# A change to a kernel

A Trainium2 kernel in raw Bass. Each change is traced through the code before it is run; then its result is given, and at the end why.

## The kernel

This version passes the check below. Parts that the changes do not touch are left out, as marked.

~~~python
import concourse.bass as bass
from concourse import mybir
from contextlib import ExitStack
def kernel_body(
    nc: bass.Bass,
    x: bass.AP,
    norm_w: bass.AP,
    in_proj_w: bass.AP,
    conv_w: bass.AP,
    conv_b: bass.AP,
    A_log: bass.AP,
    D: bass.AP,
# ... lines 13 to 24 left out
):
# ... lines 26 to 29 left out
    B, L, DM = x.shape
    H = A_log.shape[0]
    DI = out_proj_w.shape[1]
    HD = DI // H
    TAPS = conv_w.shape[1]
    E, S, _ = slot_embeds.shape
    HID = w1.shape[2]
    P = 128
    CT = DI // P
    NT = L // P
    SL = E * S
    MT = SL // P
    HC = HID // P
    BP = 2
    TP = BP * NT
    W = BP * L
# ... lines 46 to 54 left out
    with ctx:
        def sb(name, shape, dt=fp32):
            return ctx.enter_context(nc.sbuf_tensor(name, shape, dt))
        per_pass = {}
        def sem(name, count=1):
            per_pass[name] = count
            return name, [ctx.enter_context(nc.semaphore(f"{name}_{j}")) for j in range(2)]
        def wait(eng, s, j, it, k=None):
            name, sems = s
            n = per_pass[name]
            eng.wait_ge(sems[j], it * n + (n if k is None else k))
        def wait_before(eng, s, j, it):
            name, sems = s
            if it:
                eng.wait_ge(sems[j], it * per_pass[name])
# ... lines 70 to 81 left out
        wo_nat = as_loaded[:, (ROW_BLOCKS + 6 + MT) * P:(ROW_BLOCKS + 6 + MT + CT) * P]
        se_sq = as_loaded[:, (ROW_BLOCKS + 6 + MT + CT) * P:(ROW_BLOCKS + 7 + MT + CT) * P]
        spare = as_loaded[:, (ROW_BLOCKS + 7 + MT + CT) * P:(ROW_BLOCKS + 7 + MT + 2 * CT + 2 * BP * CT) * P]
        spare = spare.rearrange("p (n k d) -> p n k d", k=CT, d=P)
        diag_d = spare[:, 0, :, :]
        wo_gated = [spare[:, 1 + BP * j:1 + BP * (j + 1), :, :] for j in range(2)]
        dt_nat = sb("dt_nat", [H, P])
        winT = sb("winT", [P, ROWS])
        woT = sb("woT", [P, CT, P])
# ... lines 91 to 93 left out
        convw = sb("convw", [P, CT, TAPS])
        d_col = sb("d_col", [P, CT])
# ... lines 96 to 101 left out
        RNW = RCB + CT
# ... lines 103 to 117 left out
        combT = sb("combT", [P, B, MT, L])
# ... lines 119 to 121 left out
        bst = two("bst", [P, TP, 6])
# ... lines 123 to 126 left out
        basis = two("basis", [P, TP, P])
        mods_bc = two("mods_bc", [P, BP, 5, P])
        xntok = two("xntok", [P, TP, P])
        xnT = two("xnT", [P, W])
        zsT = two("zsT", [P, CT, W])
        xcT = two("xcT", [P, CT, W])
        xhT = two("xhT", [P, CT, W])
# ... lines 134 to 139 left out
        gm = two("gm", [P, BP, 3, P])
# ... lines 141 to 143 left out
        rshift = two("rshift", [P, NT], bf16)
        cshift = two("cshift", [P, MT], bf16)
        rcs = two("rcs", [P, MT])
        lt_sb = [t[:, 0:NT, :] for t in seg_e]
        e_disp = [t[:, 0:NT, :] for t in seg_m]
        dtx = [t[:, :, :].rearrange("p k t -> p (k t)").rearrange("p (t c) -> p t c", t=TP) for t in xcT]
        xn2T = CTr
        slots = [t[:, :].rearrange("p (m d) -> p m d", m=MT) for t in BT]
        bank = [ctx.enter_context(nc.psum_tensor(f"bank{i}", [P, 512], fp32)) for i in range(8)]
        s_c, s_vec, s_wmod, s_wmod_b, s_w, s_dt, s_wo, s_se, s_small = [
            ctx.enter_context(nc.semaphore(n))
            for n in ("s_c", "s_vec", "s_wmod", "s_wmod_b", "s_w", "s_dt", "s_wo", "s_se", "s_small")]
        s_pool = ctx.enter_context(nc.semaphore("s_pool"))
        s_pe0 = ctx.enter_context(nc.semaphore("s_pe0"))
        s_dve0 = ctx.enter_context(nc.semaphore("s_dve0"))
        s_act0 = ctx.enter_context(nc.semaphore("s_act0"))
        s_ready = ctx.enter_context(nc.semaphore("s_ready"))
        s_mod = ctx.enter_context(nc.semaphore("s_mod"))
        s_eo_ones = ctx.enter_context(nc.semaphore("s_eo_ones"))
        x_in = sem("x_in", 16)
        mods_in = sem("mods_in", 16 * BP)
        var_done = sem("var_done")
        root_done = sem("root_done", 2)
        h_done = sem("h_done")
        ms_done = sem("ms_done")
        basis_done = sem("basis_done", 2)
        xn_done = sem("xn_done")
        xnT_ps = sem("xnT_ps")
        xnT_done = sem("xnT_done")
        pool_own = sem("pool_own", 17)
        proj_ps = sem("proj_ps", 5)
        z_ps = sem("z_ps", 2)
        nabs_done = sem("nabs_done")
        edt_done = sem("edt_done")
        rec_done = sem("rec_done")
        xbc_done = sem("xbc_done", 4)
        conv_done = sem("conv_done", 2)
        silu_done = sem("silu_done", 4)
        w_done = sem("w_done")
        cum_ps = sem("cum_ps")
        parts_done = sem("parts_done")
        parts_ps = sem("parts_ps")
        ksm_done = sem("ksm_done")
        rsm_in = sem("rsm_in", 16)
        g_ps = sem("g_ps", 2)
        g_done = sem("g_done", 2)
        xht_ps = sem("xht_ps", 2)
        dtx_done = sem("dtx_done", 2)
        seg_ps = sem("seg_ps", 6)
        seg_done = sem("seg_done", 6)
        m_done = sem("m_done", 6)
        y_ps = sem("y_ps", 2)
        yg_done = sem("yg_done", 2)
        o_ps = sem("o_ps", 2)
        var2_done = sem("var2_done", 2)
        var_root_done = sem("var_root_done", 2)
        h2_done = sem("h2_done", 2)
        ms2_done = sem("ms2_done", 2)
        ms_root_done = sem("ms_root_done", 2)
        xn2_done = sem("xn2_done", 2)
        xn2T_ps = sem("xn2T_ps", 2)
        xn2T_done = sem("xn2T_done", 2)
        lt_ps = sem("lt_ps", 4)
        lt_done = sem("lt_done", 4)
        rshift_done = sem("rshift_done", 2)
        ls_ps = sem("ls_ps", 4)
        cshift_done = sem("cshift_done", 2)
        shift_ps = sem("shift_ps", 8)
        disp_done = sem("disp_done", 4)
        comb_done = sem("comb_done", 4)
        slots_ps = sem("slots_ps", 4)
# ... lines 215 to 221 stand in the diff
        w2_sb = two("w2_sb", [P, HC, P])
        act_h = [zsT[0], zsT[1]], [xcT[0], xcT[1]]
        eoT = seg_e[0][:, 0:2, :].rearrange("p a (b e s) -> p (a b) e s", e=2, s=S)
        w1_in = sem("w1_in", 16)
        w2_in = sem("w2_in", 16)
        hid_ps = sem("hid_ps", HC)
        gelu_done = sem("gelu_done", HC)
        eoT_ps = sem("eoT_ps")
        eoT_done = sem("eoT_done")
        eo_ps = ctx.enter_context(nc.semaphore("eo_ps"))
        eo_done = ctx.enter_context(nc.semaphore("eo_done"))
        comb_out_ps = sem("comb_out_ps", NT)
        y_out = sem("y_out")
        y_sent = sem("y_sent", 16)
        rden_done = ctx.enter_context(nc.semaphore("rden_done"))
        rden = two("rden", [P, NT])
        mod_dram = nc.dram_tensor("mod_dram", (B, 6 * P), fp32, kind="Internal").ap()
        PASSES = B // (2 * BP)
        EARLY = B - BP
        VV, NABS, EDT, U, U2, PP, DTH, WD = range(8)
        U4 = NABS
        POOL_VAR1, POOL_MS1, POOL_DT, POOL_BASIS, POOL_VAR, POOL_MS = 1, 2, 2, 13, 14, 16
        N_VEC, N_SMALL = 16 * 6, 16 * (3 + H)
        POOL_IDENT, POOL_IDENT_B, POOL_ALL = 2, 12, 16
        POOL_SE = POOL_ALL + 2
        PE_C, PE_MOD, PE_W, PE_VEC, PE_ROWS, PE_WO, PE_SE = 1, (2, 5), 3, 4, 6, 7, 8
        DVE_C, DVE_CS, DVE_VEC, DVE_G, DVE_ROWS, DVE_GATED = 1, 3, 4, 5, 7, 11
        ACT_TANH = 1
        ACT_WIN = ACT_TANH + 2
        ACT_SE = ACT_WIN + MT
        ACT_SE_UNIT = ACT_SE + 1
        ACT_SMALL = ACT_SE_UNIT + 1
        ACT_WO = ACT_SMALL + 1
        ACT_SN = ACT_WO + 1
        ACT_RSM = ACT_SN + 1
        def pipeline(eng, visits, once=()):
            todo = sorted([(turns[j + 2 * it], n, j, it) for n, (turns, _) in enumerate(visits)
                           for it in range(PASSES) for j in range(2)]
                          + [(turn, n, None, None) for n, (turn, _) in enumerate(once)])
            for _, n, j, it in todo:
                if j is None:
                    once[n][1]()
                    continue
                visits[n][1](j, it)
        def of_batch(bi):
            return slice(bi * NT, (bi + 1) * NT)
        def tile_cols(t, n=P):
            return slice(t * n, t * n + n)
        block = ctx.enter_context(nc.Block())
        @block.sync
        def _(sp):
            x_v = x.rearrange("b (n p) d -> p (b n) d", p=P)
            out_v = out.rearrange("b (n p) d -> p (b n) d", p=P)
            def load_x(j, it):
                sp.dma_start(xin[j][:, :, :], x_v[:, bass.ds(it * 2 * TP + j * TP, TP), :]).then_inc(x_in[1][j], 16)
            sp.dma_start(c_nat[:, :], c).then_inc(s_c, 16)
            load_x(0, 0)
            sp.dma_start(w_nat[:, :, :],
                         in_proj_w[0:ROW_BLOCKS * P, :].rearrange("(n p) d -> p n d", p=P)).then_inc(s_w, 16)
            load_x(1, 0)
            sp.dma_start(wmod_sb[:, 2 * P:6 * P], wmod[:, 2 * P:6 * P]).then_inc(s_wmod_b, 16)
            sp.dma_start(convw[:, :, :], conv_w.rearrange("(c p) k -> p c k", p=P)).then_inc(s_small, 16)
            sp.dma_start(dtb_row[:, :],
                         dt_bias.rearrange("(o h) -> o h", o=1).broadcast_to((P, H))).then_inc(s_small, 16)
            sp.dma_start(expA_row[:, :],
                         A_log.rearrange("(o h) -> o h", o=1).broadcast_to((P, H))).then_inc(s_small, 16)
            for h in range(H):
                sp.dma_start(d_col[(h % 2) * HD:(h % 2 + 1) * HD, h // 2:h // 2 + 1],
                             D[h:h + 1].rearrange("(o h) -> o h", o=1).broadcast_to((HD, 1))).then_inc(s_small, 16)
            sp.dma_start(se_nat[:, :, :],
                         slot_embeds.rearrange("(n a) s d -> (a s) n d", a=P // S)).then_inc(s_se, 16)
            sp.dma_start(wo_nat[:, :], out_proj_w).then_inc(s_wo, 16)
            def load_mods(j, it):
                m0 = 2 if it == 0 else 0
                for bi in range(BP):
                    sp.dma_start(mods_bc[j][:, bi, m0:5, :].rearrange("p m d -> p (m d)"),
                                 mod_dram[bass.ds(it * 2 * BP + (j * BP + bi), 1), m0 * P:5 * P].broadcast_to((P, (5 - m0) * P))
# ... lines 299 to 334 left out
            for it in range(B // 2):
                for j in range(2):
                    wait(sp, y_out, j, it)
                    sp.dma_start(out_v[:, bass.ds((it * 2 + j) * NT, NT), :],
                                 x1tok[:, of_batch(it * 2 + j), :]).then_inc(y_sent[1][j], 16)
# ... lines 340 to 342 left out
        def _(pool):
# ... lines 344 to 357 left out
            nc.gpsimd.tensor_single_scalar(neg_ident[:, :], ident[:, :], -1.0, ALU.mult).then_inc(s_pool, 1)
            nc.gpsimd.affine_select(out=future[:, :], in_=future[:, :], compare_op=ALU.is_ge, fill=-1e30, base=0,
                                    pattern=[[1, P]], channel_multiplier=-1).then_inc(s_pool, 1)
            nc.gpsimd.tensor_tensor(blk[:, 0, :], ident[:, PART_ROW:PART_ROW + H],
                                    ident[:, PART_ROW + H:PART_ROW + 2 * H], ALU.add).then_inc(s_pool, 1)
            pool.wait_ge(s_pool, 15)
            nc.gpsimd.tensor_tensor(blk[:, 1, :], blk[:, 0, :],
                                    ident[:, PART_ROW + 2 * H:PART_ROW + 3 * H], ALU.add).then_inc(s_pool, 1)
# ... lines 366 to 370 left out
            def inverse_root(kind, done, at, ready, src, k, tiles):
                def visit(j, it):
                    wait(pool, done, j, it, k)
                    nc.gpsimd.tensor_scalar(root[j][:, tiles], src(j)[:, tiles],
                                            (LN_EPS, RMS_EPS, NORM_FLOOR ** 2 / DM)[kind], None,
                                            ALU.max if kind == 2 else ALU.add).then_inc(pool_own[1][j], 1)
                    wait(pool, pool_own, j, it, at)
                    nc.gpsimd.tensor_tensor(root[j][:, tiles], root[j][:, tiles], neg_half[:, tiles], ALU.pow
                                            ).then_inc(ready[1][j], 1)
                return visit
            def var_root(bi):
                return inverse_root(0, var2_done, POOL_VAR + bi, var_root_done, variances, bi + 1, of_batch(bi))
            def ms_root(bi):
                return inverse_root(2, ms2_done, POOL_MS + bi, ms_root_done, mean_squares, bi + 1, of_batch(bi))
            def add_basis(j, it):
                wait(pool, h_done, j, it)
                wait(pool, mods_in, j, it)
                for bi in range(BP):
                    t = slice(bi * NT, (bi + 1) * NT)
                    q = nc.gpsimd.tensor_tensor(basis[j][:, t, :], hh[j][:, t, :],
                                                mods_bc[j][:, bi, 2, :].unsqueeze(1).broadcast_to((P, NT, P)), ALU.mult)
                q.then_inc(pool_own[1][j], 1)
                wait(pool, pool_own, j, it, POOL_BASIS)
                nc.gpsimd.tensor_tensor(basis[j][:, :, :], basis[j][:, :, :], xin[j][:, :, :], ALU.add
# ... lines 395 to 397 left out
            def gate_weights(j, it):
# ... lines 399 to 401 left out
                for bi in range(BP):
                    q = nc.gpsimd.tensor_tensor(wo_gated[j][:, bi, :, :], woT[:, :, :],
                                                mods_bc[j][:, bi, 2, :].unsqueeze(1).broadcast_to((P, CT, P)), ALU.mult)
                q.then_inc(basis_done[1][j], 1)
            def softplus(j, it):
# ... lines 407 to 410 left out
                nc.gpsimd.tensor_tensor(d[:, U, :], d[:, U, :], d[:, EDT, :], ALU.mult).then_inc(pool_own[1][j], 1)
                wait(pool, pool_own, j, it, POOL_DT + 2)
                nc.gpsimd.tensor_tensor(d[:, U2, :], d[:, U, :], d[:, U, :], ALU.mult).then_inc(pool_own[1][j], 1)
                wait(pool, pool_own, j, it, POOL_DT + 3)
                nc.gpsimd.tensor_tensor(d[:, U4, :], d[:, U2, :], d[:, U2, :], ALU.mult)
                for k, to in ((0, DTH), (2, EDT), (4, PP)):
                    q = nc.gpsimd.tensor_scalar(d[:, to, :], d[:, U2, :], 2.0 * ATANH[k + 1], 2.0 * ATANH[k],
                                                ALU.mult, ALU.add)
                q.then_inc(pool_own[1][j], 1)
                wait(pool, pool_own, j, it, POOL_DT + 4)
                nc.gpsimd.tensor_tensor(d[:, PP, :], d[:, PP, :], d[:, U4, :], ALU.mult).then_inc(pool_own[1][j], 1)
                wait(pool, pool_own, j, it, POOL_DT + 5)
                nc.gpsimd.tensor_tensor(d[:, PP, :], d[:, PP, :], d[:, EDT, :], ALU.add).then_inc(pool_own[1][j], 1)
                wait(pool, pool_own, j, it, POOL_DT + 6)
                nc.gpsimd.tensor_tensor(d[:, PP, :], d[:, PP, :], d[:, U4, :], ALU.mult).then_inc(pool_own[1][j], 1)
                wait(pool, pool_own, j, it, POOL_DT + 7)
                nc.gpsimd.tensor_tensor(d[:, PP, :], d[:, PP, :], d[:, DTH, :], ALU.add).then_inc(pool_own[1][j], 1)
                wait(pool, pool_own, j, it, POOL_DT + 8)
                nc.gpsimd.tensor_tensor(d[:, PP, :], d[:, PP, :], d[:, U, :], ALU.mult).then_inc(pool_own[1][j], 1)
                wait(pool, pool_own, j, it, POOL_DT + 9)
                nc.gpsimd.tensor_tensor(d[:, DTH, :], d[:, PP, :], d[:, VV, :], ALU.add).then_inc(pool_own[1][j], 1)
# ... lines 432 to 434 left out
                nc.gpsimd.tensor_tensor(d[:, WD, :].rearrange("p (t h) -> p t h", h=H),
                                        d[:, DTH, :].rearrange("p (t h) -> p t h", h=H),
                                        expA_t[:, :].unsqueeze(1).broadcast_to((P, TP, H)), ALU.mult
# ... lines 438 to 448 left out
        def _(pe):
# ... lines 450 to 458 left out
            def first_mods(j):
                o = bank[5 + j][:, :].rearrange("p (b m d) -> p b m d", b=BP, m=2)
                for bi in range(BP):
                    b = j * BP + bi
                    nc.tensor.matmul(o[:, bi, :, :].rearrange("p m d -> p (m d)"), cs[:, b:b + 1].broadcast_to((P, P)),
                                     wmod_sb[:, 0:2 * P], start=bi == 0, stop=False, skip_group_check=True)
                nc.tensor.matmul(o[:, :, 1, :], one.broadcast_to((P, P)), one.unsqueeze(1).broadcast_to((P, BP, P)),
# ... lines 466 to 481 left out
            def t_wo():
                pe.wait_ge(s_dve0, DVE_ROWS)
                pe.wait_ge(s_wo, 16)
                for k in range(CT):
# ... lines 486 to 501 left out
            def t_xn2(bi):
                def visit(j, it):
                    wait(pe, xn2_done, j, it, bi + 1)
                    for n in range(NT):
                        q = nc.tensor.transpose(bank[4 * j + bi][:, L + n * P:L + (n + 1) * P],
# ... lines 507 to 522 left out
            def project2(j, it):
                wait(pe, nabs_done, j, it)
                mm(bank[4 * j + 3][:, :], winT[:, C0:C0 + P], xnT[j][:, :]).then_inc(proj_ps[1][j], 1)
                wait(pe, xbc_done, j, it, 3)
                mm(bank[4 * j + 2][:, :], winT[:, Z0:Z0 + P], xnT[j][:, :]).then_inc(z_ps[1][j], 1)
            def project3(j, it):
                wait(pe, xbc_done, j, it, 4)
                mm(bank[4 * j + 3][:, :], winT[:, Z0 + P:Z0 + 2 * P], xnT[j][:, :]).then_inc(z_ps[1][j], 1)
            def scores(j, it):
                wait(pe, xbc_done, j, it)
                for bi in range(BP):
                    wait(pe, conv_done, j, it, bi + 1)
                    o = bank[4 * j + bi]
                    t0 = bi * L
                    mm(o[:, 0:L], BT[j][:, t0:t0 + P], CTr[j][:, t0:t0 + L])
                    mm(o[:, L:L + P], BT[j][:, t0 + P:t0 + L], CTr[j][:, t0 + P:t0 + L]).then_inc(g_ps[1][j], 1)
            def running_sums(j, it):
# ... lines 540 to 543 left out
                w4 = dv[j][:, WD, :].rearrange("p (b n h) -> p b n h", b=BP, n=NT)
                o4 = o[:, 0:TP * H].rearrange("p (b n h) -> p b n h", b=BP, n=NT)
# ... lines 546 to 552 left out
            def t_xh(j, it):
                for bi in range(BP):
                    wait(pe, g_done, j, it, bi + 1)
                    wait(pe, silu_done, j, it, 4)
                    for n in range(NT):
                        for k in range(CT):
                            t = bi * NT + n
                            q = nc.tensor.transpose(bank[4 * j + bi][:, tile_cols(n * CT + k)],
                                                    xhT[j][:, k, tile_cols(t)], ident[:, :])
                    q.then_inc(xht_ps[1][j], 1)
            def segment(f):
                def visit(j, it):
# ... lines 565 to 573 left out
                    if g < 2:
                        mm(o[:, :], ksm[j][:, bi * L:bi * L + P],
                           rsm[j][:, 2 * g:2 * g + 2, bi * L:(bi + 1) * L], stop=False)
                        mm(o[:, :].rearrange("p (h t) -> p h t", h=2)[:, :, 0:P], ident_b[:, :],
                           future[:, :].unsqueeze(1).broadcast_to((P, 2, P)), start=False).then_inc(seg_ps[1][j], 1)
                    else:
                        mm(o[:, :], ksm[j][:, bi * L + P:bi * L + L],
                           rsm[j][:, :, bi * L + P:(bi + 1) * L], stop=False)
# ... lines 582 to 584 left out
            def y_of(bi):
                def visit(j, it):
# ... lines 587 to 589 left out
                    for k in range(CT):
                        nc.tensor.matmul(bank[4 * j + bi][:, k * L:(k + 1) * L], diag_d[:, k, :],
                                         xhT[j][:, k, bi * L:(bi + 1) * L], start=k == 0, stop=False,
                                         skip_group_check=True)
                    wait(pe, m_done, j, it, 3 * bi + 3)
                    for g in range(NT):
                        for h in range(H):
                            o = bank[4 * j + bi][(h % 2) * HD:(h % 2 + 1) * HD, (h // 2) * L:(h // 2 + 1) * L]
                            if g == 0:
                                s = seg_m[j][:, h // 2, (h % 2) * L:(h % 2 + 1) * L]
                            else:
                                o, s = o[:, P:L], seg_m[j][:, 2, tile_cols(h)]
# ... lines 602 to 605 left out
            def project_out(bi):
                def visit(j, it):
                    wait(pe, yg_done, j, it, bi + 1)
                    wait(pe, basis_done, j, it)
                    for n in range(NT):
                        t = bi * NT + n
                        for k in range(CT):
                            q = mm(bank[4 * j + bi][:, tile_cols(n)], xhT[j][:, k, tile_cols(t)], wo_gated[j][:, bi, k, :],
                                   start=k == 0, stop=k == CT - 1)
# ... lines 615 to 631 left out
            def t_logits(bi):
                def visit(j, it):
# ... lines 634 to 638 left out
                    for m in range(MT):
                        o = by_slot(j, bi, m // 2)
                        for n in range(NT):
                            at = (m % 2) * L + n * P
# ... lines 643 to 648 left out
            def shifts(bi):
                def visit(j, it):
# ... lines 651 to 658 left out
                    for m2 in range(2):
                        for n in range(NT):
                            q = nc.tensor.matmul(by_slot(j, bi, m2)[:, :].rearrange("p (m t) -> p m t", m=2)[:, :, tile_cols(n)],
# ... lines 662 to 767 left out
        def _(act):
# ... lines 769 to 774 left out
            vecs = [
                (RB1, E * HC, b1.rearrange("e (c p) -> (e c) p", p=P)),
                (RB2, E, b2),
                (RCB, CT, conv_b.rearrange("(c p) -> c p", p=P)),
# ... lines 779 to 782 left out
            for r0, n, src in vecs:
                act.dma_start(vec_nat[r0:r0 + n, :], src).then_inc(s_vec, 16)
# ... lines 785 to 805 left out
            def copy_wo():
                act.wait_ge(s_pe0, PE_WO)
                A(woT[:, :, :], bank[7][:, 0:CT * P].rearrange("p (k d) -> p k d", k=CT), ACT.Copy).then_inc(s_act0, 1)
# ... lines 809 to 812 left out
            def small_rows():
                act.wait_ge(s_small, N_SMALL)
                A(expA_t[:, :], expA_row[:, :], ACT.Exp)
                for k in range(CT):
                    q = A(diag_d[:, k, :], ident[:, :], ACT.Identity, scale=d_col[:, k:k + 1])
                q.then_inc(s_act0, 1)
            def mods(j, it, bi):
                return bass.ds(it * 2 * BP + j * BP + bi, 1)
            def squares(j, unused, tiles):
                for t in tiles:
# ... lines 823 to 836 left out
            def copy_xn2T(bi):
                def visit(j, it):
                    wait(act, xn2T_ps, j, it, bi + 1)
                    A(xn2T[j][:, bi * L:(bi + 1) * L], bank[4 * j + bi][:, L:2 * L], ACT.Copy
                      ).then_inc(xn2T_done[1][j], 1)
                return visit
            def first_tap(j, it):
                for k in range(CT):
                    wait(act, proj_ps, j, it, k + 2)
                    A(xcT[j][:, k, :], bank[4 * j + k][:, :], ACT.Identity, bias=vecT[:, RCB + k:RCB + k + 1],
                      scale=convw[:, k, TAPS - 1:TAPS]).then_inc(xbc_done[1][j], 1)
                wait(act, proj_ps, j, it, 4)
                A(BT[j][:, :], bank[4 * j + 2][:, :], ACT.Copy).then_inc(xbc_done[1][j], 1)
# ... lines 850 to 852 left out
            def copy_c(j, it):
                wait(act, proj_ps, j, it, 5)
                A(CTr[j][:, :], bank[4 * j + 3][:, :], ACT.Copy).then_inc(xbc_done[1][j], 1)
# ... lines 856 to 860 left out
            def silu_x(k):
                def visit(j, it):
                    wait(act, conv_done, j, it, k + 1)
                    A(xhT[j][:, k, :], xcT[j][:, k, :], ACT.Silu).then_inc(silu_done[1][j], 1)
                return visit
            def copy_scores(j, it):
                for bi in range(BP):
# ... lines 868 to 879 left out
                return visit
            def copy_logits(bi):
                def visit(j, it):
                    for n in range(NT):
                        wait(act, lt_ps, j, it, 2 * bi + n + 1)
                        A(lt_sb[j][:, n, :], bank[4 * j + (2, 0)[bi] + n][:, :], ACT.Copy).then_inc(lt_done[1][j], 1)
                return visit
            def exps(bi):
                def visit(j, it):
                    for n in range(NT):
                        wait(act, shift_ps, j, it, 4 * bi + n + 1)
                        A(e_disp[j][:, n, :], bank[4 * j + (2, 0)[bi] + n][:, :], ACT.Exp).then_inc(disp_done[1][j], 1)
                    for m2 in range(2):
                        wait(act, shift_ps, j, it, 4 * bi + NT + m2 + 1)
                        A(combT[:, mods(j, it, bi), 2 * m2:2 * m2 + 2, :].rearrange("p b m t -> p (b m t)"),
                          bank[4 * j + (0, 2)[bi] + m2][:, :], ACT.Exp).then_inc(comb_done[1][j], 1)
                return visit
            def copy_slotsT(bi):
                def visit(j, it):
                    wait(act, slotsT_ps, j, it, bi + 1)
                    A(slotsT[:, :, mods(j, it, bi), :].rearrange("p e b s -> p e (b s)"),
                      bank[4 * j + 2][:, :].rearrange("p (e s) -> p e s", e=E),
                      ACT.Identity, scale=vecT[:, RG:RG + 1]).then_inc(slotsT_done[1][j], 1)
                return visit
            visits = [((0, 6, 53, 56), mean_squares1), ((3, 12, 61, 65), copy_xnT), ((7, 14, 63, 68), exp_dt),
                      ((8, 15, 64, 69), first_tap), ((9, 17, 66, 73), copy_c), ((16, 22, 70, 76), silu_z(0)),
                      ((18, 24, 71, 78), silu_z(1)), ((19, 25, 72, 79), silu_x(0)), ((20, 26, 74, 80), silu_x(1)),
                      ((21, 29, 75, 83), copy_scores), ((23, 31, 77, 85), copy_parts), ((27, 33, 81, 87), decay(0)),
                      ((28, 34, 82, 88), decay(1)), ((30, 35, 84, 89), decay(2)), ((32, 38, 86, 92), decay(3)),
                      ((36, 39, 90, 93), decay(4)), ((37, 40, 91, 94), decay(5)),
                      ((41, 42, 95, 98), mean_squares2(0)), ((43, 47, 96, 101), mean_squares2(1)),
                      ((44, 48, 97, 102), copy_xn2T(0)), ((45, 49, 99, 103), copy_logits(0)),
                      ((46, 50, 100, 104), copy_xn2T(1)), ((51, 52, 105, 106), exps(0)),
                      ((54, 57, 107, 109), copy_logits(1)), ((55, 58, 108, 110), copy_slotsT(0)),
                      ((59, 60, 111, 112), exps(1)), ((62, 67, 113, 114), copy_slotsT(1))]
            pipeline(act, visits, once=[(1, scale_win), (2, slot_squares), (4, unit_slots), (5, small_rows),
                                        (10, copy_wo), (11, copy_sn), (13, lambda: rsm_rows(1).then_inc(s_act0, 1))])
            def gelus(it):
                for j in range(2):
                    for k in range(HC):
                        wait(act, hid_ps, j, it, k + 1)
                        wait_before(act, eoT_ps, j, it)
                        A(act_h[j][k // 2][:, k % 2, :], bank[k][:, :], ACT.Gelu,
                          bias=vecT[:, bass.ds(it * 2 * HC + (RB1 + j * HC + k), 1)]).then_inc(gelu_done[1][j], 1)
            def copy_eo(it):
                for g in range(2):
                    act.wait_ge(eo_ps, it * 2 + (g + 1))
                    A(eo[:, 4 * g:4 * g + 4, bass.ds(it, 1), 0:P].rearrange("p b m d -> p b (m d)"),
                      bank[6 + g][:, :].rearrange("p (b d) -> p b d", b=4), ACT.Copy).then_inc(eo_done, 1)
            gelus(0)
            for it in range(E // 2 - 1):
                gelus(it + 1)
                copy_eo(it)
            copy_eo(E // 2 - 1)
        @block.vector
        def _(dve):
            V = nc.vector
            n0 = [0]
            def step0(q):
                n0[0] += 1
                q.then_inc(s_dve0, 1)
                dve.wait_ge(s_dve0, n0[0])
            dve.wait_ge(s_pe0, PE_C)
            step0(V.tensor_copy(cT[:, :], bank[0][:, P:P + B]))
            assert n0[0] == DVE_C
            dve.wait_ge(s_act0, ACT_TANH)
            step0(V.scalar_tensor_tensor(cs[:, :], cs_t[:, :], 1.0, cT[:, :], ALU.add, ALU.mult))
            step0(V.tensor_scalar(cs[:, :], cs[:, :], 0.5, None, ALU.mult))
            assert n0[0] == DVE_CS
            done = [{own_norm1[0]: 0, own_rest[0]: 0} for _ in range(2)]
            def step(j, it, q, own=own_rest):
                name, sems = own
# ... lines 952 to 957 stand in the diff
                if layer == 0:
# ... lines 959 to 968 stand in the diff
                wait(dve, x_in, j, it)
# ... lines 970 to 975 stand in the diff
                    centre(j, it, 1, [bi], own_rest)
                return visit
            def vectors():
                dve.wait_ge(s_pe0, PE_VEC)
                step0(V.tensor_copy(vecT[:, :], bank[0][:, 0:VR]))
                assert n0[0] == DVE_VEC
                step0(V.tensor_tensor(g_all[:, :], vecT[:, RG:RG + 1], vecT[:, RSG:RSG + 1], ALU.mult))
                assert n0[0] == DVE_G
            def gate_of(g, sg):
                step0(V.tensor_scalar(sg, g, 0.0, 2.0, ALU.is_ge, ALU.mult))
                V.tensor_scalar(sg, sg, 1.0, None, ALU.subtract)
                step0(V.scalar_tensor_tensor(g, g, -1.0, g, ALU.mult, ALU.max))
                step0(V.tensor_scalar(g, g, 0.25, None, ALU.max))
                step0(V.tensor_tensor(g, g, sg, ALU.mult))
            def rows_of_mods():
                dve.wait_ge(s_pe0, PE_ROWS)
                for g, o in ((0, bank[7]), (1, bank[4])):
                    q = V.tensor_copy(mod_rows[:, 3 * g:3 * g + 3, :], o[0:B, 0:3 * P].rearrange("b (m d) -> b m d", m=3))
                step0(q)
                step0(V.tensor_copy(gbT[:, :], bank[7][:, 3 * P:3 * P + B]))
                assert n0[0] == DVE_ROWS
                gate_of(mod_rows[:, 2, :], sgn_r[:, :])
                assert n0[0] == DVE_GATED
            def gate_columns():
                gate_of(gbT[:, :], sgn_T[:, :])
                dve.wait_ge(s_small, N_SMALL)
                dve.wait_ge(s_pool, POOL_ALL)
            def mod_of(j, it, bi, m):
                if it == 0 and m < 2:
                    return bank[5 + j][:, (2 * bi + m) * P:(2 * bi + m + 1) * P]
                return mods_bc[j][:, bi, m, :]
            def centre(j, it, layer, batches, own):
                for bi in batches:
# ... lines 1009 to 1016 stand in the diff
                                                   mod_of(j, it, bi, 3 * layer), ALU.mult, ALU.add)
                return q
            def centre1(j, it):
                if it:
                    wait(dve, mods_in, j, it)
                else:
                    dve.wait_ge(s_pe0, PE_MOD[j])
                wait(dve, var_done, j, it)
                centre(j, it, 0, range(BP), own_norm1)
            def modulate1(j, it):
                wait(dve, root_done, j, it, 1)
                modulation(j, it, 0, range(BP)).then_inc(h_done[1][j], 1)
            def modulate2(bi):
                def visit(j, it):
                    wait(dve, var_root_done, j, it, bi + 1)
                    modulation(j, it, 1, [bi]).then_inc(h2_done[1][j], 1)
                return visit
            def unit1(j, it):
                wait(dve, root_done, j, it, 2)
                V.tensor_tensor(xntok[j][:, :, :], hh[j][:, :, :], root[j][:, :].unsqueeze(2).broadcast_to((P, TP, P)),
                                ALU.mult).then_inc(xn_done[1][j], 1)
            def unit2(bi):
                def visit(j, it):
                    wait(dve, ms_root_done, j, it, bi + 1)
                    V.tensor_tensor(xn2tok[j][:, of_batch(bi), 0:P], hh[j][:, of_batch(bi), :],
                                    root[j][:, of_batch(bi)].unsqueeze(2).broadcast_to((P, NT, P)), ALU.mult
                                    ).then_inc(xn2_done[1][j], 1)
                return visit
            def dt_in(j, it):
                wait(dve, proj_ps, j, it, 1)
                d = dv[j]
                step(j, it, V.tensor_tensor(d[:, VV, :].rearrange("p (t h) -> p t h", h=H),
                                            bank[4 * j + 3][:, 0:TP * H].rearrange("p (t h) -> p t h", h=H),
                                            dtb_row[:, :].unsqueeze(1).broadcast_to((P, TP, H)), ALU.add))
                V.scalar_tensor_tensor(d[:, NABS, :], d[:, VV, :], -1.0, d[:, VV, :], ALU.mult, ALU.min
                                       ).then_inc(nabs_done[1][j], 1)
            def softplus_steps(j, it):
                wait(dve, edt_done, j, it)
# ... lines 1055 to 1078 stand in the diff
                            wait(dve, own_rest, j, it, last[n])
                        last[n] = 0
                        try:
                            q = next(chains[n])
                        except StopIteration:
                            chains[n] = None
                            continue
                        if q is not None:
                            done[j][name] = done[j][name] % per_pass[name] + 1
                            last[n] = done[j][name]
                            q.then_inc(sems[j], 1)
            def parts(j, it):
                wait(dve, cum_ps, j, it)
                cum = bank[4 * j + 2][:, 0:TP * H].rearrange("p (t h) -> p t h", h=H)
                r = dv[j][:, PP, :].rearrange("p (t h) -> p t h", h=H)
                def part(i):
                    return Q[j][:, :, PART_ROW + i * H:PART_ROW + (i + 1) * H]
                step(j, it, V.tensor_copy(part(0), cum))
                step(j, it, V.tensor_tensor(r, cum, part(0), ALU.subtract))
                step(j, it, V.tensor_copy(part(1), r))
                step(j, it, V.tensor_tensor(r, r, part(1), ALU.subtract))
                V.tensor_copy(part(2), r).then_inc(parts_done[1][j], 1)
            def dt_times_x(j, it):
                for bi in range(BP):
                    wait(dve, xht_ps, j, it, bi + 1)
                    V.tensor_tensor(
                        dtx[j][:, bi * NT:(bi + 1) * NT, :].rearrange("p t (h d) -> p (t h) d", h=H),
                        bank[4 * j + bi][:, :].rearrange("p (g d) -> p g d", d=HD),
                        dv[j][:, DTH, bi * NT * H:(bi + 1) * NT * H].unsqueeze(2).broadcast_to((P, NT * H, HD)),
                        ALU.mult).then_inc(dtx_done[1][j], 1)
            def weigh(f):
                def visit(j, it):
                    bi, g = divmod(f, 3)
                    wait(dve, seg_done, j, it, f + 1)
                    if f >= 3:
                        wait(dve, y_ps, j, it, 1)
                    if g < 2:
                        n, s = 2, gm[j][:, bi, 0:2, :].rearrange("p n t -> p (n t)")
                    else:
                        n, s = H, gm[j][:, bi, 2, :]
                    w = 512 // n
                    V.tensor_tensor(seg_m[j][:, g, :].rearrange("p (h t) -> p h t", h=n),
                                    seg_e[j][:, g, :].rearrange("p (h t) -> p h t", h=n),
                                    s.unsqueeze(1).broadcast_to((P, n, w)), ALU.mult).then_inc(m_done[1][j], 1)
                return visit
            def gate(bi):
                def visit(j, it):
                    wait(dve, y_ps, j, it, bi + 1)
                    v = (slice(None), slice(None), slice(bi * L, (bi + 1) * L))
                    V.tensor_tensor(xhT[j][v], bank[4 * j + bi][:, :].rearrange("p (k t) -> p k t", k=CT), zsT[j][v],
                                    ALU.mult).then_inc(yg_done[1][j], 1)
                return visit
            def x1(bi):
# ... lines 1132 to 1140 stand in the diff
                    wait(dve, lt_done, j, it, 2 * bi + 2)
                    with nc.allow_low_precision("the shift of a softmax"):
                        V.reduce_max(rshift[j][:, :], lt_sb[j][:, :, :], AX.X).then_inc(rshift_done[1][j], 1)
                return visit
            def slot_max(bi):
                def visit(j, it):
                    for m2 in range(2):
                        wait(dve, ls_ps, j, it, 2 * bi + m2 + 1)
                        with nc.allow_low_precision("the shift of a softmax"):
                            q = V.reduce_max(cshift[j][:, 2 * m2:2 * m2 + 2],
                                             bank[4 * j + (0, 2)[bi] + m2][:, :].rearrange("p (m t) -> p m t", m=2), AX.X)
                    q.then_inc(cshift_done[1][j], 1)
                return visit
# ... lines 1154 to 1164 stand in the diff
                return visit
            visits = [((0, 4, 52, 57), statistics1), ((1, 5, 54, 59), centre1), ((2, 8, 58, 61), modulate1),
                      ((6, 11, 66, 68), unit1), ((10, 13, 71, 73), dt_in), ((12, 14, 72, 74), conv_and_softplus),
                      ((15, 16, 75, 77), parts), ((17, 21, 76, 81), dt_times_x), ((18, 24, 78, 84), weigh(0)),
                      ((19, 25, 79, 85), weigh(1)), ((20, 26, 80, 86), weigh(2)), ((22, 31, 82, 91), gate(0)),
                      ((23, 32, 83, 92), weigh(3)), ((27, 33, 87, 94), weigh(4)), ((28, 35, 88, 95), weigh(5)),
                      ((29, 37, 89, 96), x1(0)), ((30, 38, 90, 98), statistics2(0)),
                      ((34, 41, 93, 101), modulate2(0)), ((36, 42, 97, 102), gate(1)), ((39, 45, 99, 105), x1(1)),
                      ((40, 46, 100, 106), statistics2(1)), ((43, 48, 103, 108), modulate2(1)),
                      ((44, 50, 104, 109), unit2(0)), ((47, 53, 107, 111), unit2(1)),
                      ((49, 55, 110, 113), token_max(0)), ((51, 56, 112, 114), slot_max(0)),
                      ((60, 62, 115, 117), norm_slots(0)), ((63, 65, 116, 119), token_max(1)),
                      ((64, 67, 118, 120), slot_max(1)), ((69, 70, 121, 122), norm_slots(1))]
            pipeline(dve, visits, once=[(3, vectors), (7, rows_of_mods), (9, gate_columns)])
            for it in range(E // 2):
                for j in range(2):
                    wait(dve, eoT_ps, j, it)
                    if it:
                        dve.wait_ge(eo_ps, it * 2)
                    V.scalar_tensor_tensor(eoT[:, :, j, :], bank[4 + j][:, :].rearrange("p (b s) -> p b s", b=B),
                                           vecT[:, bass.ds(it * 2 + (RB2 + j), 1)],
                                           gbT[:, :].unsqueeze(2).broadcast_to((P, B, S)), ALU.add, ALU.mult
                                           ).then_inc(eoT_done[1][j], 1)
            for it in range(B // 2):
                for j in range(2):
                    for n in range(NT):
                        wait(dve, comb_out_ps, j, it, n + 1)
                        ps = bank[2 * j + n]
                        q = V.reciprocal(rden[j][:, n:n + 1], ps[:, P:P + 1])
                    q.then_inc(rden_done, 1)
                    dve.wait_ge(rden_done, it * 2 + (j + 1))
                    for n in range(NT):
                        t = (it * 2 + j) * NT + n
                        q = V.scalar_tensor_tensor(x1tok[:, t, :], bank[2 * j + n][:, 0:P], rden[j][:, n:n + 1],
                                                   x1tok[:, t, :], ALU.mult, ALU.add)
                    q.then_inc(y_out[1][j], 1)
_INS = ["L0_attn_x", "L0_attn_norm_w", "L0_attn_in_proj_w", "L0_attn_conv_w", "L0_attn_conv_b", "L0_attn_A_log",
        "L0_attn_D", "L0_attn_dt_bias", "L0_attn_out_proj_w", "L0_ffn_norm_gamma", "L0_ffn_slot_norm_gamma",
        "L0_ffn_slot_embeds", "L0_ffn_w1", "L0_ffn_b1", "L0_ffn_w2", "L0_ffn_b2", "L0_c", "L0_wmod"]
def kernel(**inputs):
    import numpy as _np
    import concourse.bacc as _bacc
    from concourse import mybir as _mybir
    from concourse.bass_utils import run_bass_kernel_spmd as _run
    nc = _bacc.Bacc("TRN2", target_bir_lowering=False, num_devices=1)
    arrays, args = {}, []
    for name in _INS:
        a = _np.ascontiguousarray(inputs[name])
        arrays[f"in_{name}_dram"] = a
        args.append(nc.dram_tensor(f"in_{name}_dram", a.shape, _mybir.dt.from_np(a.dtype), kind="ExternalInput").ap())
    shape = inputs["L0_attn_x"].shape
    args.append(nc.dram_tensor("out_0_dram", shape, _mybir.dt.float32, kind="ExternalOutput").ap())
    kernel_body(nc, *args)
    r = _run(nc, [arrays], core_ids=[0])
    return r.results[0]["out_0_dram"]
~~~

## The check

Each version is built for the chip and then run in the instruction-level simulator with its race detector on. The run must end, and the outputs must be finite and agree with the reference within bounds. A version can fail by a data race, a semaphore race, a deadlock, NaN or inf, wrong values, a read of memory that it has not written, or a refusal by the build. The simulator fills memory that was never written with NaN and refuses most reads of bytes that still belong to an earlier tile.

## Change 1, to the kernel above

~~~diff
--- before.py
+++ after.py
@@ -215,7 +215,7 @@
         slots_done = sem("slots_done", 2)
         slotsT_ps = sem("slotsT_ps", 2)
         slotsT_done = sem("slotsT_done", 2)
-        STEPS = {"norm1": 2, "rest": 18}
+        STEPS = {"norm1": 5, "rest": 22}
         own_norm1 = sem("own_norm1", STEPS["norm1"])
         own_rest = sem("own_rest", STEPS["rest"])
         w1_sb = two("w1_sb", [P, HID])
@@ -952,6 +952,12 @@
                 done[j][name] = done[j][name] % per_pass[name] + 1
                 q.then_inc(sems[j], 1)
                 wait(dve, own, j, it, done[j][name])
+            held = {}
+            def note(j, q, own=own_rest):
+                name, sems = own
+                done[j][name] = done[j][name] % per_pass[name] + 1
+                q.then_inc(sems[j], 1)
+                return done[j][name]
             def x1_tile(j, it, t, n=1):
                 return x1tok[:, bass.ds(it * 2 * TP + (j * TP + t), n), :]
             def layer_input(layer, j, it, t):
@@ -959,10 +965,9 @@
                     return xin[j][:, t, :]
                 return x1_tile(j, it, t).rearrange("p t d -> p (t d)")
             def statistics_of(j, it, layer, tiles, own, done_signal):
-                for t in tiles:
-                    q = V.bn_stats(bst[j][:, t, :], layer_input(layer, j, it, t))
-                step(j, it, q, own)
-                for t in tiles:
+                counts = [note(j, V.bn_stats(bst[j][:, t, :], layer_input(layer, j, it, t)), own) for t in tiles]
+                for t, k in zip(tiles, counts):
+                    wait(dve, own, j, it, k)
                     q = V.bn_aggr(mv[j][:, t, :], bst[j][:, t, :])
                 q.then_inc(done_signal[1][j], 1)
             def statistics1(j, it):
@@ -970,6 +975,7 @@
                 statistics_of(j, it, 0, range(TP), own_norm1, var_done)
             def statistics2(bi):
                 def visit(j, it):
+                    wait(dve, own_rest, j, it, held[j, "x1"])
                     statistics_of(j, it, 1, range(bi * NT, (bi + 1) * NT), own_rest, var2_done)
                     wait(dve, var2_done, j, it, bi + 1)
                     wait(dve, mods_in, j, it)
@@ -1009,8 +1015,9 @@
                     for t in range(bi * NT, (bi + 1) * NT):
                         q = V.scalar_tensor_tensor(hh[j][:, t, :], layer_input(layer, j, it, t), mv[j][:, t, 0:1],
                                                    mod_of(j, it, bi, 3 * layer + 1), ALU.subtract, ALU.mult)
-                step(j, it, q, own)
+                held[j, layer] = note(j, q, own)
             def modulation(j, it, layer, batches):
+                wait(dve, (own_norm1, own_rest)[layer], j, it, held[j, layer])
                 for bi in batches:
                     for t in range(bi * NT, (bi + 1) * NT):
                         q = V.scalar_tensor_tensor(hh[j][:, t, :], hh[j][:, t, :], root[j][:, t:t + 1],
@@ -1055,24 +1062,23 @@
                 d = dv[j]
                 yield V.tensor_scalar(d[:, U, :], d[:, EDT, :], 2.0, None, ALU.add)
                 V.reciprocal(d[:, U, :], d[:, U, :]).then_inc(rec_done[1][j], 1)
-            def conv_steps(j, it):
-                for k in range(CT):
-                    wait(dve, xbc_done, j, it, k + 1)
-                    acc = xcT[j][:, k, :].rearrange("p (b t) -> p b t", b=BP)
-                    src = bank[4 * j + k][:, :].rearrange("p (b t) -> p b t", b=BP)
-                    for back in range(1, TAPS):
-                        q = V.scalar_tensor_tensor(acc[:, :, back:L], src[:, :, 0:L - back],
-                                                   convw[:, k, TAPS - 1 - back:TAPS - back],
-                                                   acc[:, :, back:L], ALU.mult, ALU.add)
-                        if back < TAPS - 1:
-                            yield q
-                    q.then_inc(conv_done[1][j], 1)
-                    yield None
+            def conv_steps(j, it, k):
+                wait(dve, xbc_done, j, it, k + 1)
+                acc = xcT[j][:, k, :].rearrange("p (b t) -> p b t", b=BP)
+                src = bank[4 * j + k][:, :].rearrange("p (b t) -> p b t", b=BP)
+                for back in range(1, TAPS):
+                    q = V.scalar_tensor_tensor(acc[:, :, back:L], src[:, :, 0:L - back],
+                                               convw[:, k, TAPS - 1 - back:TAPS - back],
+                                               acc[:, :, back:L], ALU.mult, ALU.add)
+                    if back < TAPS - 1:
+                        yield q
+                q.then_inc(conv_done[1][j], 1)
+                yield None
             def conv_and_softplus(j, it):
                 name, sems = own_rest
-                chains, last = [conv_steps(j, it), softplus_steps(j, it)], [0, 0]
+                chains, last = [conv_steps(j, it, 0), softplus_steps(j, it), conv_steps(j, it, 1)], [0, 0, 0]
                 while any(chains):
-                    for n in range(2):
+                    for n in range(3):
                         if chains[n] is None:
                             continue
                         if last[n]:
@@ -1132,9 +1138,9 @@
                 def visit(j, it):
                     wait(dve, basis_done, j, it, 1)
                     wait(dve, o_ps, j, it, bi + 1)
-                    step(j, it, V.tensor_tensor(x1_tile(j, it, bi * NT, NT),
-                                                bank[4 * j + bi][:, 0:L].rearrange("p (t d) -> p t d", t=NT),
-                                                basis[j][:, of_batch(bi), :], ALU.add))
+                    held[j, "x1"] = note(j, V.tensor_tensor(x1_tile(j, it, bi * NT, NT),
+                                                            bank[4 * j + bi][:, 0:L].rearrange("p (t d) -> p t d", t=NT),
+                                                            basis[j][:, of_batch(bi), :], ALU.add))
                 return visit
             def token_max(bi):
                 def visit(j, it):
@@ -1154,11 +1160,12 @@
             def norm_slots(bi):
                 def visit(j, it):
                     ps = [bank[4 * j + (2, 0)[bi] + m2][:, 0:2 * (P + 1)].rearrange("p (m d) -> p m d", m=2) for m2 in range(2)]
+                    counts = []
                     for m2 in range(2):
                         wait(dve, slots_ps, j, it, 2 * bi + m2 + 1)
-                        q = V.reciprocal(rcs[j][:, 2 * m2:2 * m2 + 2], ps[m2][:, :, P])
-                    step(j, it, q)
+                        counts.append(note(j, V.reciprocal(rcs[j][:, 2 * m2:2 * m2 + 2], ps[m2][:, :, P])))
                     for m2 in range(2):
+                        wait(dve, own_rest, j, it, counts[m2])
                         q = V.tensor_tensor(slots[j][:, 2 * m2:2 * m2 + 2, :], ps[m2][:, :, 0:P],
                                             rcs[j][:, 2 * m2:2 * m2 + 2].unsqueeze(2).broadcast_to((P, 2, P)), ALU.mult)
                     q.then_inc(slots_done[1][j], 1)
~~~

### Trace

1. Hunks in order.
- `STEPS`: norm1 2→5, rest 18→22, the per-pass totals of `own_norm1` and `own_rest`.
- New dict `held` and helper `note`: count and increment, no wait.
- `statistics_of`: each `bn_stats` gets its own count, and each `bn_aggr` waits for its tile's count (`bst`, `mv`).
- `statistics2`: waits for `held[j, "x1"]` first (`x1tok`).
- `centre`: end wait dropped. `modulation` waits for `held[j, layer]` (`hh`).
- `conv_steps` takes `k`; `conv_and_softplus` runs three chains (`xcT`, banks 4j and 4j+1, `conv_done`, `rec_done`).
- `x1`: wait dropped, count held.
- `norm_slots`: a count per reciprocal, a wait per product (`rcs`, `slots`).

2. Sizes. `xcT` is [P, CT, W] and a bank of 512 fp32 holds one W = BP*L, so L = 256, NT = 2, TP = 4. `PASSES` is 2 from the four turns per visit, so B = 8. MT = 4 fits `2 * m2:2 * m2 + 2`. CT = 2 fits the proj_ps and conv_done counts.

3. Does norm1 total 5? `statistics1` notes 4 `bn_stats`, counts 1..4. `centre1` notes one, count 5. Old total: 1+1 = 2. The constant agrees.

4. Does rest total 22? With the old constant 18: statistics2 2, centre layer 1 2, dt_in 1, softplus 1, conv CT*(TAPS-2), parts 4, x1 2, norm_slots 2. That is 14 plus conv, so conv is 4 and TAPS is 4. New: statistics2 2*2 = 4, centre 2, dt_in 1, softplus 1, conv 4, parts 4, x1 2, norm_slots 2*2 = 4, total 22. The modulo `done % 22 + 1` brings the next pass back to 1, and `wait` adds it*22.

5. Can passes mix on `own_rest[j]`? For j=0 the last first-pass user is norm_slots(1) at turn 69; the first second-pass user is dt_in at 71. For j=1: 70 and 73. `own_norm1` is used for j=0 at turns 0, 1, 2, then 52, 54, 58, and for j=1 at 4, 5, 8, then 57, 59, 61. No mixing of `it`.

6. `statistics_of`, first pass j=0: four `bn_stats` raise own_norm1 to 1, 2, 3, 4; then wait ≥1, aggr 0; wait ≥2, aggr 1; wait ≥3, aggr 2; wait ≥4, aggr 3 with var_done. Second pass: 6, 7, 8, 9. Can value 1 be met by a different increment? All increments come from VectorE, which the Trainium skill's TensorE page calls strict FIFO, so the first to land is tile 0's. Each `bn_aggr` reads only `bst[j][:, t, :]`, covered by its count. statistics2(0) does the same for tiles 0 and 1, statistics2(1) for 2 and 3. The last `bn_aggr` has waited for every `bn_stats`, as before.

7. Does `centre` read a finished `mv`? `centre1` waits var_done. In statistics2, `wait(dve, var2_done, j, it, bi + 1)` stands before `centre(j, it, 1, [bi], own_rest)`. Both waits remain.

8. `centre` to `modulation`: `hh` is rewritten in place, so a missing wait would be the same-engine read-after-write that the Trainium skill's VectorE page warns is stale. Modulation now begins with `wait(dve, (own_norm1, own_rest)[layer], j, it, held[j, layer])`. Layer 0: held 5 on own_norm1. Layer 1, bi=0: set at turn 30, used at 34. bi=1: set at 40, used at 43, so the second set comes after the first use. j=1: 38 to 41 and 46 to 48. Second pass j=0: 90 to 93, 100 to 103; j=1: 98 to 101, 106 to 108. Layer 0: 1 to 2, 5 to 8, 54 to 58, 59 to 61. The dict never holds the wrong batch, and `it` matches.

9. What else leaned on the wait after `centre`? In the gap only other visits run: 3 `vectors` before centre1 of j=1, 6 unit1(0) and 7 rows_of_mods inside the 5 to 8 gap. rows_of_mods reads banks 7 and 4 into `mod_rows`, no overlap with `hh[1]`. In the first pass centre1 reads bank 5+j, columns of m=1; modulation reads m=0 of the same bank, so that bank is still owed to VectorE until h_done. The instruction carrying h_done comes after the new wait, hence centre is finished when h_done rises. PE's lines reusing banks 5 and 6 are left out, but they already have to outlast modulation.

10. `x1`: it writes `x1_tile` and reads bank 4j+bi. Is anything of the same j between x1 and statistics2? Turns 29→30, 39→40 for j=0; 37→38, 45→46 for j=1; second pass 89→90, 96→98, 99→100, 105→106. statistics2 opens with the wait on `held[j, "x1"]`, before `bn_stats` and before `centre`, both readers of x1tok. The bank's next printed PE writer, `t_xn2`, waits for xn2_done, raised by unit2 well after that wait. The `basis` reader is finished too before the second-pass h_done that `add_basis` needs.

11. Three chains, with own_rest at a before the visit.
- Trip 1: n=0 waits xbc_done 1, back=1 on k=0, count a+1. n=1 waits edt_done, `d[:, U, :]` written, a+2. n=2 waits xbc_done 2, back=1 on k=1, a+3.
- Trip 2: n=0 waits a+1, back=2, a+4. n=1 waits a+2, reciprocal with rec_done, chain ends. n=2 waits a+3, back=2, a+5.
- Trip 3: n=0 waits a+4, back=3, conv_done. n=2 waits a+5, back=3, conv_done.
- Trip 4: both stop.
Five counts, as before. The `None` yield leaves `last[n]` at 0, so no stray wait. Each chain waits for its own previous write of `acc`.

12. Does the conv order still suit conv_done consumers? k=0 issues its increment before k=1, on one strict FIFO engine. `silu_x(0)` reads k=0 after value 1, `silu_x(1)` reads k=1 after 2; `scores` overwrites bank 4j after 1 and bank 4j+1 after 2. The k=1 readers of bank 4j+1 are all issued by then and earlier ones waited upon. No early overwrite.

13. Could the moved wait on xbc_done 2 close a cycle? The reciprocal (rec_done) now sits behind it. xbc_done 2 comes from ACT `first_tap`, after proj_ps 3. ACT runs exp_dt at 7 and first_tap at 8; exp_dt needs nabs_done, raised in dt_in before this visit. proj_ps 3 precedes proj_ps 4 (B in bank 4j+2), and `cum_ps` uses that bank later. The body of project1 and PE's turn list are left out; no printed line makes proj_ps 3 depend on rec_done. `project2` needs only nabs_done. Pool's softplus waits on rec_done and feeds w_done, a later stage. No cycle among printed lines.

14. norm_slots, bi=0: wait slots_ps 1, reciprocal rcs[0:2], count c; wait slots_ps 2, reciprocal rcs[2:4], c+1. Then wait c, product m2=0; wait c+1, product m2=1 with slots_done. Each product reads its own rcs pair and a PSUM bank already waited for. One PSUM tensor input each; the other is SBUF, so operands stay legal.

15. Names: `held` and `note` are defined in the vector block after `step`, before every visit runs. `note(j, q, own)` matches its signature; `tiles` is a `range`, so iterating twice works. No buffer grows.

16. Weighing: all counts match the constants, every removed wait reappears before the first dependent read, and FIFO increments keep partial counts unambiguous. The riskiest new access is the in-place `hh` read in `modulation`, closed by its wait on `held[j, layer]`; next is the later reciprocal behind xbc_done 2, where the PE turn list is unseen. The forecast is that the version passes.

Verdict before the run: it passes the check (chance of passing: 90 in 100).

### Result

The version passed the check.

## Why change 1 passed

A near version failed with a data race:

~~~text
RaceCondition: Single-core race (core 0)
READ(rcs0) without proper synchronization with prior op WRITE(rcs0) which is DVE instruction #198, but this READ is only synchronized with DVE instructions through #197.
Prior Instruction I-2343 : DVE Reciprocal wait:S[slots_ps_0]>=4 out=[dt.float32@rcs0_set+2:[[4, 128], [1, 2]]] in=[dt.float32@bank1_set+128:[[512, 128], [129, 2]]]  update:S[own_rest_0]++1
Current Instruction I-2347 : DVE TensorTensor wait:S[own_rest_0]>=1 out=[dt.float32@BT0_set+256:[[512, 128], [1, 256]]] in=[dt.float32@bank1_set:[[512, 128], [129, 2], [1, 128]], dt.float32@rcs0_set+2:[[4, 128], [1, 2], [0, 128]]] op=AluOpType.mult  update:S[slots_done_0]++1
~~~

From that version to this one:

~~~diff
--- before.py
+++ after.py
@@ -216,5 +216,5 @@
         slotsT_ps = sem("slotsT_ps", 2)
         slotsT_done = sem("slotsT_done", 2)
-        STEPS = {"norm1": 5, "rest": 21}
+        STEPS = {"norm1": 5, "rest": 22}
         own_norm1 = sem("own_norm1", STEPS["norm1"])
         own_rest = sem("own_rest", STEPS["rest"])
~~~

The risk is the count in `STEPS`. `note` returns `done[j][name] % per_pass[name] + 1`, and `wait` adds `it * n`. The constant must therefore equal the increments issued per pass.

Change 1 makes 22 on `own_rest`: `bn_stats` 4, `centre` 2, `dt_in` 1, softplus 1, convolution 4, `parts` 4, `x1` 2, reciprocals 4. `STEPS = {..., "rest": 22}` matches.

The near version differs only in having 21. In the first pass the last `norm_slots(1)` issues increments 21 and 22. The first gets count 21. The second gets 21 % 21 + 1 = 1.

The message shows exactly this. The Reciprocal waiting `slots_ps_0>=4` writes `rcs0_set+2`. The TensorTensor reading it waits only `own_rest_0>=1`, a value met long before. The product before it waited for 21, so the message's "only synchronized with DVE instructions through #197" stops one short of #198.

With 22 the wait becomes `>= 22`, which only that Reciprocal's increment completes. The deciding rule comes from the code's arithmetic. The message confirms that the checker wants the semaphore wait even between these two instructions of one engine, VectorE.

On a chip. No chip run of this version is shown, and a pass in the simulator leaves that open.

The trace in hindsight. The forecast was right. Step 4 decided it: it counted 22 increments against the constant, and step 14 traced the two `rcs` pairs each to its own count. The near run fails in that same place, with the total one too low.

One clause is false, without effect on the forecast. Step 13 says that `project2` needs only nabs_done, but the printed `project2` also has `wait(pe, xbc_done, j, it, 3)` before its second product. ScalarE's `first_tap` raises that count after proj_ps 4, and no printed line makes it depend on rec_done.

Step 4 took the convolution's 4 from the old constant 18, because the value of `TAPS` is not printed. The near version's wrap to 1 on the last increment supports 22. Step 13 rested on the left-out order of the TensorE turns and the left-out body of `exp_dt`; the pass settles that no deadlock arises there in the simulator. Step 9's left-out reuse of banks 5 and 6 is settled only to the same extent. Step 16 ranked the `hh` read as riskiest, though the near run broke at `rcs`.

To carry over. When a change splits one counted step into several on a semaphore whose waits use a per-pass total, recount every increment of one pass and compare with the constant. A total one too small wraps the last count to 1, and its wait then orders nothing.
